# A change to a kernel

A Trainium2 kernel in raw Bass. Each change is traced through the code before it is run; then its result is given, and at the end why.

## The inputs

The reference program's inputs, by name, type and shape:

~~~text
x: float32 [2048, 64]
adj: int32 [2048, 2048]
L0_gnn_W: float32 [64, 64]
L0_gnn_a: float32 [128, 1]
L1_gnn_W: float32 [64, 64]
L1_gnn_a: float32 [128, 1]
L2_gnn_W: float32 [2, 64, 64]
L2_gnn_lin_w: float32 [2, 128, 32]
L2_gnn_lin_b: float32 [2, 32]
L2_gnn_attn: float32 [2, 32, 1]
L2_gnn_mlp_w: float32 [192, 64]
L2_gnn_mlp_b: float32 [64]
L3_gnn_w_k: float32 [64, 8]
L3_gnn_w_q: float32 [64, 8]
~~~

## The kernel

This version passes the check below. Parts that the changes do not touch are left out, as marked.

~~~python
import math
from contextlib import ExitStack
import concourse.bass as bass
from concourse import mybir
P = 128
N = 2048
F = 64
NB = N // P
CH = 1024
NCH = N // CH
CB = CH // P
HB = CB // 2
BANK = 512
U = 4
GAT = 4
# ... lines 16 to 18 left out
WIN = 32
# ... lines 20 to 22 left out
SPAN = WIN * EXPS * 128 * (1 - 2.0 ** -12)
SLOPE = 0.2
FIX = GAT
REACH = 8.1
LEAN = 5.5 * 128
PARTS = 3
KR = PARTS * PARTS * EMB
# ... lines 30 to 32 left out
for _name, _width in (("ident", P), ("center", P), ("pick", 2), ("wt", GAT * 2 * (F + 2)),
                      ("half", 2), ("win", WIN), ("wTt", GAT * P), ("av", GAT * 2), ("lwT", 2 * P), ("atv", 2),
# ... lines 35 to 41 left out
def program(nc, xT_d, cst_d, late_d, adjT_d, out_d):
# ... lines 43 to 46 left out
    with ctx:
        def sb(name, shape, dt=f32):
            return ctx.enter_context(nc.sbuf_tensor(name, shape, dt))
        def ps(name, shape):
            return ctx.enter_context(nc.psum_tensor(name, shape, f32))
        def sem(name):
            return ctx.enter_context(nc.semaphore(name))
# ... lines 54 to 61 left out
        aB = sb("aB", [P, N])
        KQ = wB[:].bitcast(bf16).rearrange("p (c t n) -> p c t n", c=NCH, t=2)
        accf = aB
        row3 = sb("row3", [PARTS, CH], bf16)
# ... lines 66 to 73 left out
        ident, center, pick = const("ident"), const("center"), const("pick")
        wt = const("wt").rearrange("p (l k) -> p l k", l=GAT)
        wt4 = const("wt").rearrange("p (l h f) -> p l h f", l=GAT, h=2)
        half = const("half")
        mw = const("mw").rearrange("p (t f) -> p t f", t=3)
        wkq, mb, win = const("wkq"), const("mb"), const("win")
        restore = const("restore")
        wTt = const("wTt")[0:F].rearrange("p (l k) -> p l k", l=GAT)
        av = const("av")[0:F].rearrange("p (l t) -> p l t", l=GAT)
        lwT = const("lwT")[0:32].rearrange("p (l k) -> p l k", l=2)
        atv, lbv = const("atv")[0:32], const("lbv")[0:32]
# ... lines 85 to 90 stand in the diff
        mhalf = sb("mhalf", [P, CB])
        lnS = sb("lnS", [P, 1])
        cb = sb("cb", [P, 2])
        x = sb("x", [P, NCH, BANK])
        xq = sb("xq", [P, NCH, BANK])
        hq = sb("hq", [P, NCH, BANK])
        g = sb("g", [P, NCH, BANK])
        h0 = sb("h0", [P, NCH, BANK])
        h1 = sb("h1", [P, NCH, BANK])
        sS = sb("sS", [P, BANK])
        pS = big[:, 5 * N:5 * N + CH].bitcast(f32)
# ... lines 102 to 107 left out
        sq = sb("sq", [P, NCH, BANK])
        Wh = [sb(f"Wh{k}", [P, NB, F]) for k in range(2)]
        level = sb("level", [P, NB, WIN], bf16)
        gridz = sb("gridz", [P, NB, WIN])
        code = gridz[:].rearrange("p b w -> p (b w)")
        uv = [sb(f"uv{k}", [P, NB, 2]) for k in range(2)]
        v8 = [sb(f"v8{k}", [P, NB]) for k in range(2)]
        v2 = [sb(f"v2{k}", [P, NB]) for k in range(2)]
        vext = sb("vext", [P, 2])
        rowx = sb("rowx", [2, 1])
        diag2 = sb("diag2", [2, 2])
        rng = sb("rng", [P, 4])
        wsq = sb("wsq", [F, FIX])
        normsq = sb("normsq", [P, FIX])
        norm = sb("norm", [P, FIX])
        bound = sb("bound", [P, FIX])
        step = sb("step", [P, FIX])
# ... lines 125 to 130 stand in the diff
        rr = sb("rr", [P, NB])
        ff = sb("ff", [P, NB])
        ffk = sb("ffk", [P, NB])
        wS = sb("wS", [P, CB])
        r1 = sb("r1", [P, CB])
        r2 = sb("r2", [P, CB])
        w3 = sb("w3", [P, NB, PARTS], bf16)
        kq = sb("kq", [P, CB, 2, EMB])
        kqr = sb("kqr", [P, CB, 2, EMB])
        parts = sb("parts", [P, CB, 2, PARTS, EMB], bf16)
        Kst = sb("Kst", [P, CB, KPAD], bf16)
# ... lines 142 to 149 left out
        X = [ps(f"X{k}", [P, CH]) for k in range(2)]
        PROD = [ps(f"PROD{k}", [P, BANK]) for k in range(2)]
        S = ps("S", [P, BANK])
        M = ps("M", [P, BANK])
# ... lines 154 to 163 left out
        consts = sem("consts")
# ... lines 165 to 181 left out
        wrow_ready = sem("wrow_ready")
        wB_psum = sem("wB_psum")
        wB_ready = sem("wB_ready")
# ... lines 185 to 190 left out
        level_ready = sem("level_ready")
        nv_param = sem("nv_param")
        wsquare_ready = sem("wsquare_ready")
        reachsq_ready = sem("reachsq_ready")
        reach_ready = sem("reach_ready")
        wsq_ready = sem("wsq_ready")
        norm_psum = sem("norm_psum")
        normsq_ready = sem("normsq_ready")
        norm_ready = sem("norm_ready")
        top_psum = sem("top_psum")
# ... lines 201 to 206 stand in the diff
        p_free = sem("p_free")
        p_added = sem("p_added")
        prod_done = sem("prod_done")
        s_copied = sem("s_copied")
        p_copied = sem("p_copied")
        sum_psum = sem("sum_psum")
        rec_ready = sem("rec_ready")
        rec_psum = sem("rec_psum")
        om_ready = sem("om_ready")
        t_ready = sem("t_ready")
# ... lines 217 to 244 left out
        q_psum = sem("q_psum")
        z_ready = sem("z_ready")
        zT_psum = sem("zT_psum")
        y_ready = sem("y_ready")
        out_ready = sem("out_ready")
        TURN = [(PROD[0], PROD[1]), (M, PROD[1])]
        LOWER = [(M, S), (M, PROD[1])]
        LAG = 5
        back = [X[0][:, BANK:CH], M[:]]
        ADD_BEHIND = ({3: (1,), 6: (4,), 8: (5,), 12: (10,)}, {3: (1,), 5: (2, 3), 7: (4,)})
# ... lines 255 to 261 stand in the diff
            return ((0, 1, 4, 5, 10), (0, 1, 2, 3, 4))[c_all % NCH]
        def first_sum(c_all):
            return next(k for k in range(1, NB, 2) if k not in added(c_all))
        def added_by(c_all, k):
            return ADDS * (c_all - 1) + max(added(c_all).index(k), 1)
        def kept(c, k):
            return att[c][:, (k + CB) % NB if c == 0 else k, :]
        def blocks(c, hh):
            return slice(CB * c + HB * hh, CB * c + HB * (hh + 1))
# ... lines 271 to 279 stand in the diff
            return (X[1][:, 0:BANK] if n % 2 == 0 else M, EB[n % 2])[hh]
        def slot(n):
            return stage[:, SLOT_OF[n], :] if SLOT_OF[n] < 8 else aB[:, CH:N].bitcast(i32)
        def uses(n):
            return sum(1 for m in range(n + 1) if SLOT_OF[m] == SLOT_OF[n])
        def by_dve(n):
            return n < NB and n % 3 == 0
        def copies_by_dve(n):
            return sum(1 for m in range(n + 1) if by_dve(m))
        def copies_by_act(n):
# ... lines 290 to 294 left out
        def feat(hh):
            return slice(F * hh, F * (hh + 1))
        def cols(c):
            return slice(c * CH, (c + 1) * CH)
        def half_cols(c, hh):
            return slice(c * CH + hh * BANK, c * CH + (hh + 1) * BANK)
# ... lines 301 to 308 left out
                        sp.wait_ge(adj8_dve, copies_by_dve(held[-1]))
                b = n % NB
                sp.dma_start(slot(n), adjT_d[b * P:(b + 1) * P, cols(n // NB)]).then_inc(ld_adj[SLOT_OF[n]], 16)
            sp.dma_start(late[:], late_d).then_inc(ld_late, 16)
            for c in range(NCH):
                sp.wait_ge(out_ready, c + 1)
                sp.dma_start(out_d[c], x[:, c, :]).then_inc(st_out, 16)
            sp.wait_ge(st_out, 16 * NCH)
        @block.gpsimd
        def _(pool):
# ... lines 319 to 324 stand in the diff
            pool.memset(Kst[:], 0.0).then_inc(consts, 1)
            pool.wait_ge(consts, N_C)
            n_root = [0]
            def inverse_root(dst, src):
                n_root[0] += 1
                pool.wait_ge(var_ready, n_root[0])
                pool.tensor_tensor(dst, src, mhalf[:], ALU.pow).then_inc(r_ready, 1)
            def below_one(c):
                pool.tensor_scalar(xq[:, c, :], x[:, c, :], -1.0, None, ALU.add).then_inc(xq_ready, 1)
            def mix_terms(c):
                pool.wait_ge(h0_ready, c + 1)
                pool.tensor_scalar(xq[:, c, :], h0[:, c, :], SLOPE, -(1 - SLOPE), ALU.mult, ALU.add).then_inc(xq_ready, 1)
# ... lines 337 to 341 left out
            pool.tensor_tensor(norm[:], normsq[:], mhalf[:, 0:FIX], ALU.pow).then_inc(norm_ready, 1)
# ... lines 343 to 358 left out
        def _(act):
            act.dma_start(cst[:], cst_d).then_inc(ld_c, 16)
            act.wait_ge(consts, N_C)
            def square(n):
                act.wait_ge(d_psum, n + 1)
                act.activation(sq[:, n % 2, :], centred(n)[:], ACT.Square).then_inc(sq_ready, 1)
            def w_row(n):
                act.wait_ge(wrow_psum, n + 1)
                act.activation(row3[:], EB[n % 2][:].bitcast(bf16)[0:PARTS, :], ACT.Copy).then_inc(wrow_ready, 1)
            def w_broadcast(n):
                c = n % 2
                act.wait_ge(wB_psum, n + 1)
                for hh in range(2):
                    act.activation(wB[:, half_cols(c, hh)], row_bank(n, hh)[:], ACT.Copy).then_inc(wB_ready, 1)
# ... lines 373 to 381 stand in the diff
                if t >= U:
                    act.wait_ge(p_free, (t - U) // 2 + 1)
                    if (t - U) % NB in added((t - U) // NB):
                        act.wait_ge(p_added, added_by((t - U) // NB, (t - U) % NB))
                    if (t - U) % NB >= NB - 2:
                        act.wait_ge(prod_done, (t - U) // NB + 1)
                act.activation(prob[:, t % U, :], X[t % 2][:], ACT.Exp, bias=v2[l % 2][:, k:k + 1]).then_inc(p_ready, 1)
            def sum_copy(l, c):
                act.wait_ge(p_free, (NCH * l + c + 1) * NB // 2)
                act.activation(sS[:], S[:], ACT.Copy).then_inc(s_copied, 1)
                act.wait_ge(prod_done, NCH * l + c + 1)
                act.activation(pS, PROD[c][:], ACT.Copy).then_inc(p_copied, 1)
            def elu_exp(l, c):
# ... lines 395 to 398 left out
                elif 5 <= n <= 6:
                    act.wait_ge(h_ready, n - 4)
                elif n == 7:
# ... lines 402 to 404 left out
                else:
                    ins = act.activation(eo, om, ACT.Exp, bias=lnS[:, 0:1])
# ... lines 407 to 422 left out
            def adjacency8(n):
                b, part = n % NB, cols(n // NB)
                act.wait_ge(adj_ready, n + 1)
                act.activation(adj[:, b, part], nadj[:, b, part], ACT.Identity, bias=1.0,
# ... lines 427 to 429 left out
            w_row(0)
            w_broadcast(0)
            adjacency8(4)
            adjacency8(5)
            w_row(1)
            w_broadcast(1)
            for n in range(7, NB):
                if not by_dve(n):
                    adjacency8(n)
            for l in range(GAT):
# ... lines 440 to 446 stand in the diff
                if l:
                    w_row(2 * l + 1)
                for k in range(NB):
                    exponential(l, 0, k)
                    if l == 0 and k % 2 and k < 12:
                        adjacency8(NB + 3 + k)
                        adjacency8(NB + 4 + k)
                    if l == 0 and k == 13:
# ... lines 455 to 460 stand in the diff
                    exponential(l, 1, k)
                    if k == 1:
                        sum_copy(l, 0)
                    if k == 6:
                        elu_exp(l, 0)
                    if k == 11 and l < 2:
                        square(2 * l + 2)
                    if k == 11 and l == 3:
                        square(2 * GAT - 2)
                    if k == 13 and l == 3:
# ... lines 471 to 479 left out
            def stored(c, k):
                s = NB * c + k
                act.wait_ge(s_ready, s + 1)
                act.activation(kept(c, k), X[s % 2][:], ACT.Copy).then_inc(s_stored, 1)
            def lower_row(c):
                act.wait_ge(low_psum, c + 1)
                for b in range(2):
                    act.activation(accf[:, half_cols(c, b)], LOWER[c][b][:], ACT.Copy).then_inc(low_ready, 1)
# ... lines 488 to 495 left out
            def reciprocal_copy(c):
                act.wait_ge(rowrec_psum, c + 1)
                act.activation(recB[c], (M, X[0])[c][:, 0:BANK], ACT.Copy).then_inc(recB_ready, 1)
# ... lines 499 to 505 left out
            square(2 * GAT - 1)
# ... lines 507 to 536 left out
        def _(pe):
            pe.wait_ge(consts, N_C)
# ... lines 539 to 547 left out
            for l in range(GAT):
# ... lines 549 to 552 left out
            def repeat(bank_of, count):
                for _ in range(count):
                    pe.matmul(bank_of[:, 0:BANK], bigI[:], nadj[:, 0, 0:BANK], start=True, stop=True)
            def centre(n):
# ... lines 557 to 559 left out
                elif n % 2 == 0:
# ... lines 561 to 593 left out
            def w_rows(n):
                c = n % 2
                pe.wait_ge(w3_ready, n + 1)
                for b in range(CB):
                    last = pe.transpose(EB[c][:].bitcast(bf16)[0:PARTS, b * P:(b + 1) * P], w3[:, CB * c + b, :], identb[:])
                last.then_inc(wrow_psum, 1)
            def w_broadcast(n):
                c = n % 2
                pe.wait_ge(wrow_ready, n + 1)
                for hh in range(2):
                    last = pe.matmul(row_bank(n, hh)[:], ones3[:], row3[:, hh * BANK:(hh + 1) * BANK], start=True, stop=True)
# ... lines 605 to 610 stand in the diff
                    last = pe.matmul(EB[c][feat(hh), bb * P:(bb + 1) * P], col, ident, start=True, stop=True)
                last.then_inc(rb_psum, 1)
            def reach_row():
                pe.wait_ge(vext_ready, 1)
                pe.wait_ge(p_copied, 5)
                pe.transpose(PROD[0][0:2, 0:P], vext[:], ident).then_inc(vrow_psum, 1)
            def reach_spread():
                pe.wait_ge(diag_ready, 1)
                pe.matmul(PROD[0][:, 0:2], onef2[:], diag2[:], start=True, stop=True).then_inc(range_psum, 1)
            def early_levels(l, lo, hi):
                pe.wait_ge(level_ready, 2 * l)
                pe.wait_ge(wh_ready, 2 * (2 * l + 1))
                for jb in range(lo, hi):
                    for q in range(4):
                        pe.matmul(M[WIN * q:WIN * (q + 1), :], level[:, jb, :],
                                  adj[:, jb, q * BANK:(q + 1) * BANK], start=jb == 0, stop=False)
            def top_levels(l):
                pe.wait_ge(level_ready, 2 * l + 1)
                pe.wait_ge(wB_ready, 2 * (2 * l + 1))
                for jb in range(CB if l else 0, NB):
                    if l == 0:
                        chunk_levels(0, jb)
                        continue
                    for q in range(4):
                        last = pe.matmul(M[WIN * q:WIN * (q + 1), :], level[:, jb, :],
                                         adj[:, jb, q * BANK:(q + 1) * BANK], start=jb == 0, stop=jb == NB - 1)
                if l:
                    last.then_inc(top_psum, 1)
                if l == 2:
                    root_broadcast(0)
                elif l:
                    repeat(X[0], 4)
# ... lines 643 to 649 stand in the diff
                else:
                    pe.wait_ge(adj8_act, copies_by_act(NB * c + jb))
                for q in range(2 * c, 2 * c + 2):
                    last = pe.matmul(M[WIN * q:WIN * (q + 1), :], level[:, jb, :],
# ... lines 654 to 663 stand in the diff
            def mask(l, c, k):
                t = NB * (NCH * l + c) + k
                pe.wait_ge(x_written, t + 1)
                for hh in range(2):
                    for side in range(2):
                        last = pe.matmul(X[t % 2][feat(side), hh * BANK:(hh + 1) * BANK], bigI[:, feat(side)],
                                         nadj[:, k, half_cols(c, hh)], start=False, stop=True, skip_group_check=True)
                last.then_inc(x_masked, 1)
            def products(l, c, k):
                t = NB * (NCH * l + c) + k
                pe.wait_ge(p_ready, t + 1)
                for hh in range(2):
                    last = pe.matmul(PROD[c][feat(hh), :], Wh[l % 2][:, k, :], prob[:, t % U, hh * BANK:(hh + 1) * BANK],
# ... lines 677 to 681 left out
            def sums(l, c, k):
# ... lines 683 to 690 left out
                for strip in range(4):
                    tile, hh = t - 1 + strip // 2, strip % 2
                    src = acc[c] if tile == t - 1 and k - 1 in added(c_all) else prob[:, tile % U, :]
                    last = pe.matmul(S[32 * strip:32 * strip + 32, :], onesf[:, 0:32],
                                     src[:, hh * BANK:(hh + 1) * BANK], start=k == first_sum(c_all),
# ... lines 696 to 751 left out
            pe.matmul(X[1][:, 0:FIX], onesf[0:F, 0:1].broadcast_to([F, P]), wsq[:], start=True,
                      stop=True).then_inc(norm_psum, 1)
            for n in range(NCH):
                features(n)
            for n in range(NCH):
                w_rows(n)
                w_broadcast(n)
            for l in range(GAT):
                top_levels(l)
                if l:
                    w_rows(2 * l + 1)
                repeat(M, 17 if l else 8)
# ... lines 764 to 770 stand in the diff
                    for p in range(NB // 2):
                        k = 2 * p
                        if p == 0 and l == 2:
                            pe.wait_ge(h0_ready, c + 1)
                        if c and p == NB // 2 - 1:
                            pe.wait_ge(p_ready, NB * (NCH * l + c + 1))
                            sums(l, c, k + 1)
                            products(l, c, k)
                            total(l, 1)
                            products(l, c, k + 1)
                            continue
                        if l == 0 and c == 0:
                            products(0, 0, k)
                            products(0, 0, k + 1)
                            if p == 6:
                                shift_products(0, 2, 4)
# ... lines 787 to 793 left out
                                mask(0, 1, 0)
                                mask(0, 1, 1)
                            continue
                        for i in range(2):
                            products(l, c, k + i)
                            if p < NB // 2 - 1:
                                mask(l, c, k + 2 + i)
                            else:
                                mask(l, 1, i)
                        sums(l, c, k + 1)
# ... lines 804 to 810 stand in the diff
                            total(l, 0)
                        if p == 1:
                            reciprocal_rows(l, 0)
                        if l < 2:
                            if p == 4:
                                centre(2 * l + 2)
                            if p == 5:
                                variances(2 * l + 2)
                        if l < 3:
                            if p == 2 and l == 2:
# ... lines 821 to 837 left out
                if l == 3:
                    repeat(X[0], 2)
# ... lines 840 to 842 left out
                if l < 2:
# ... lines 844 to 851 left out
                    repeat(X[0], 2)
                if l == 2:
# ... lines 854 to 857 left out
                    repeat(X[0], 4)
            def score(s):
# ... lines 860 to 862 left out
                for hh in range(2):
                    pe.matmul(X[s % 2][:, hh * BANK:(hh + 1) * BANK], bigI[:], nadj[:, jb, half_cols(c, hh)],
                              start=True, stop=False)
                for hh in range(2):
                    last = pe.matmul(X[s % 2][:, hh * BANK:(hh + 1) * BANK],
                                     KQ[0:KPAD, jb // CB, 1, (jb % CB) * P:(jb % CB + 1) * P],
                                     KQ[0:KPAD, c, 0, hh * BANK:(hh + 1) * BANK], start=False, stop=True)
# ... lines 870 to 882 left out
            def propagate(out, c, src, jb):
                for hh in range(2):
                    last = pe.matmul(out[feat(hh), :], src[:, jb, :], kept(c, jb)[:, hh * BANK:(hh + 1) * BANK],
# ... lines 886 to 892 left out
            def row_totals(c):
                pe.wait_ge(rowsum_ready, c + 1)
                for bb in range(HB):
                    last = pe.matmul((M, X[0])[c][:, 2 * bb:2 * bb + 2], sT[:, bb * P:(bb + 1) * P],
                                     ident[:, F - 1::F], start=True, stop=True)
                last.then_inc(rowsum_psum, 1)
            def spread_totals(c):
                pe.wait_ge(rowrec_ready, c + 1)
                for b in range(CB):
                    hh, bb = b % 2, b // 2
                    col = rec8[:, b:b + 1].broadcast_to([P, F])
                    last = pe.matmul((M, X[0])[c][feat(hh), bb * P:(bb + 1) * P], col, ident, start=True, stop=True)
                last.then_inc(rowrec_psum, 1)
            def turn(n):
# ... lines 907 to 909 left out
                for bb in range(HB):
                    rows = z[n % 2][:, bb * P:(bb + 1) * P]
                    if n < NCH:
                        last = pe.matmul(back[n % 2][:, bb * P:(bb + 1) * P], rows, restore, start=True, stop=True)
                    else:
                        last = pe.transpose(back[n % 2][:, bb * P:(bb + 1) * P], rows, ident)
# ... lines 916 to 965 left out
            for q in range(1, 4):
                for c in range(NCH):
                    n = NCH * q + c
                    for jb in range(NB):
# ... lines 970 to 977 left out
                        last = propagate(PROD[c] if q % 2 == 0 else X[1][:, c * BANK:(c + 1) * BANK], c, Y[(q + 1) % 2], jb)
# ... lines 979 to 989 left out
        def _(dve):
            steps = [0]
            def link(ins):
                steps[0] += 1
                ins.then_inc(dve_step, 1)
                dve.wait_ge(dve_step, steps[0])
# ... lines 996 to 1000 left out
            def split(src, dst):
                link(dve.tensor_copy(dst[0], src))
                link(dve.tensor_tensor(r1[:], src, dst[0], ALU.subtract))
                link(dve.tensor_copy(dst[1], r1[:]))
                link(dve.tensor_tensor(r2[:], r1[:], dst[1], ALU.subtract))
# ... lines 1006 to 1009 left out
            def variance(n):
                c = n % 2
                dve.wait_ge(var_psum, n + 1)
                dve.tensor_scalar(var[:, CB * c:CB * (c + 1)].rearrange("p (h b) -> p h b", h=2),
                                  sums_of(n)[:, 300:300 + CB].rearrange("p (b h) -> p h b", h=2), 1.0 / F, 1e-5,
                                  ALU.mult, ALU.add).then_inc(var_ready, 1)
# ... lines 1016 to 1019 left out
            def features(n):
# ... lines 1021 to 1025 left out
                for i in range(2):
                    raw = feature_block(n, i)[:, :, :, F:F + 2]
                    if lf < 3:
                        scale = quarter(rr, c, i).unsqueeze(3).broadcast_to([P, 2, 2, 2])
                        link(dve.tensor_tensor(dst[:, :, i, :, :], raw, scale, ALU.mult))
                    else:
                        link(dve.tensor_copy(dst[:, :, i, :, :], raw))
            def feature_rows(n, i):
# ... lines 1034 to 1036 left out
                if lf < 3:
                    scale = quarter(rr, c, i).unsqueeze(3).broadcast_to([P, 2, 2, F])
                    ins = dve.tensor_tensor(dst, raw, scale, ALU.mult)
# ... lines 1040 to 1042 left out
            def row_parts(n):
                lf, c = n // 2, n % 2
                u = uv[lf % 2][:, CB * c:CB * (c + 1), 0]
                if lf < 2:
                    link(dve.tensor_scalar(wS[:], u, -(1 - SLOPE), None, ALU.mult))
                else:
                    link(dve.tensor_scalar(wS[:], u, cb[:, lf - 2:lf - 1], -(1 - SLOPE), ALU.add, ALU.mult))
                signal(split(wS[:], [w3[:, CB * c:CB * (c + 1), k] for k in range(PARTS)]), w3_ready, n + 1)
            def value_levels(l):
# ... lines 1052 to 1054 left out
                dve.tensor_scalar(v8[par][:], v, 1 - SLOPE, None, ALU.mult)
                dve.tensor_scalar(v2[par][:], v, SLOPE, None, ALU.mult)
            def block_levels(l, lo, hi):
                v = uv[l % 2][:, lo:hi, 1]
                link(dve.scalar_tensor_tensor(gridz[:, lo:hi, :], v.unsqueeze(2).broadcast_to([P, hi - lo, WIN]),
                                              istep[:, l:l + 1], win.unsqueeze(1).broadcast_to([P, hi - lo, WIN]),
                                              ALU.mult, ALU.add))
                dve.tensor_scalar(level[:, lo:hi, :].bitcast(i16), gridz[:, lo:hi, :], 0.0, float(TOP), ALU.max,
                                  ALU.min).then_inc(level_ready, 1)
            def reach_maximum():
                dve.wait_ge(wsquare_ready, 1)
                link(dve.tensor_reduce(rowsq[:], g[:].rearrange("p c (b f) -> p (c b) f", f=F), AX.X, ALU.add))
                dve.tensor_reduce(vext[:, 0:1], rowsq[:], AX.X, ALU.max)
                dve.tensor_reduce(vext[:, 1:2], rowsq[:], AX.X, ALU.max).then_inc(vext_ready, 1)
            def reach_diagonal():
                dve.wait_ge(vrow_psum, 1)
                link(dve.tensor_reduce(rowx[:], PROD[0][0:2, 0:P], AX.X, ALU.max))
                dve.tensor_scalar(diag2[:], ident[0:2, 0:2], rowx[:], None, ALU.mult).then_inc(diag_ready, 1)
            def reach_square():
                dve.wait_ge(range_psum, 1)
                dve.tensor_scalar(rng[:, 0:1], PROD[0][:, 0:1], 1e-30, None, ALU.max).then_inc(reachsq_ready, 1)
            def reach_bound():
                dve.wait_ge(reach_ready, 1)
                link(dve.tensor_tensor(reach[:], reach[:], rng[:, 0:1], ALU.mult))
                link(dve.tensor_scalar(reach[:], reach[:], (1 - SLOPE) * 1.001 / REACH, SLOPE, ALU.mult, ALU.add))
                link(dve.tensor_scalar(bound[:, 3:4], bound[:, 3:4], reach[:], None, ALU.mult))
                link(dve.tensor_scalar(step[:, 3:4], bound[:, 3:4], 2.0 / SPAN, None, ALU.mult))
                link(dve.reciprocal(istep[:, 3:4], step[:, 3:4]))
# ... lines 1083 to 1088 stand in the diff
                dve.tensor_tensor(wsq[:], dst, dst, ALU.mult).then_inc(wsq_ready, 1)
            def weight_norms():
                dve.wait_ge(norm_psum, 1)
                dve.tensor_scalar(normsq[:], X[1][:, 0:FIX], 1e-30, None, ALU.max).then_inc(normsq_ready, 1)
            def value_bounds():
                dve.wait_ge(norm_ready, 1)
                link(dve.tensor_tensor(bound[:], norm[:], normsq[:], ALU.mult))
                link(dve.tensor_scalar(bound[:], bound[:], REACH, None, ALU.mult))
                link(dve.tensor_scalar(step[:], bound[:], 2.0 / SPAN, None, ALU.mult))
                link(dve.reciprocal(istep[:], step[:]))
# ... lines 1099 to 1104 stand in the diff
                                  ALU.min).then_inc(code_ready, 1)
            def low_rows(l, c, hh):
# ... lines 1107 to 1124 stand in the diff
                c_all = NCH * l + c
                t = NB * c_all + k
                dve.wait_ge(p_ready, t + 1)
                if k == 1:
                    ins = dve.tensor_tensor(acc[c], prob[:, (t - 1) % U, :], prob[:, t % U, :], ALU.add)
                else:
                    dve.wait_ge(p_added, added_by(c_all, k) - 1)
                    ins = dve.tensor_tensor(acc[c], acc[c], prob[:, t % U, :], ALU.add)
                ins.then_inc(p_added, 1)
            def reciprocals(l, c):
                n = NCH * l + c
                dve.wait_ge(sum_psum, n + 1)
                dve.reciprocal(rec8[:], EA[c][:, 0:CB]).then_inc(rec_ready, 1)
            def falling(l, c):
# ... lines 1139 to 1141 left out
                dve.scalar_tensor_tensor(om, pS, 0.0, EA[c][:], ALU.min, ALU.mult).then_inc(om_ready, 1)
            def rising(l, c):
                dve.wait_ge(rec_psum, NCH * l + c + 1)
                dve.wait_ge(p_copied, NCH * l + c + 1)
                signal(dve.scalar_tensor_tensor(rp, pS, 0.0, EA[c][:], ALU.max, ALU.mult), rp_ready, NCH * l + c + 1)
            def shifted(l, c):
                n = NCH * l + c
                s = 1.0 if l < 2 else 1 - SLOPE
                dve.wait_ge(xq_ready, min(n, 4 + c) + 1)
                signal(dve.scalar_tensor_tensor(tb, rp, s, xq[:, c, :], ALU.mult, ALU.add), t_ready, n + 1)
            def activated(l, c):
                n = NCH * l + c
                dve.wait_ge(e_ready, n + 1)
                ins = dve.tensor_tensor((x, x, h1)[l][:, c, :], tb, eo, ALU.add)
                if l < 2:
                    signal(ins, x_new, n + 1)
                else:
                    signal(ins, h_ready, n - 3)
            def input_rows(c):
                dve.wait_ge(rb_psum, c + 1)
                signal(dve.tensor_tensor(h0[:, c, :], g[:, c, :], EB[c][:], ALU.mult), h0_ready, c + 1)
            def mlp_rows(c):
                dve.wait_ge(ld_late, 16)
                dve.wait_ge(mlp_psum, c + 1)
                ins = dve.scalar_tensor_tensor(x[:, c, :], EB[c][:], mb, x[:, c, :], ALU.add, ALU.add)
                signal(ins, x_new, 2 * 2 + c + 1)
            def norms(c):
                dve.wait_ge(kq_psum, c + 1)
                dve.wait_ge(r_ready, 7 + 2 * c)
                b = slice(CB * c, CB * (c + 1))
                link(dve.tensor_tensor(var[:, b].rearrange("p (h b) -> p h b", h=2),
                                       EB[c][:, 0:CB].rearrange("p (b h) -> p h b", h=2),
                                       rr[:, b].rearrange("p (h b) -> p h b", h=2), ALU.mult))
                link(dve.tensor_tensor(var[:, b], var[:, b], rr[:, b], ALU.mult))
                dve.tensor_scalar(var[:, b], var[:, b], 1e-24, None, ALU.max).then_inc(var_ready, 1)
            def keys_scaled(c):
                dve.wait_ge(r_ready, 8 + 2 * c)
                b = slice(CB * c, CB * (c + 1))
                link(dve.tensor_tensor(ff[:, b], ff[:, b], rr[:, b], ALU.mult))
                link(dve.tensor_scalar(ffk[:, b], ff[:, b], 1.0 / math.sqrt(EMB), None, ALU.mult))
# ... lines 1182 to 1185 left out
                dve.tensor_tensor(new[:, :, :, 0, :], raw[:, :, :, 0:EMB], spread(ffk), ALU.mult)
                link(dve.tensor_tensor(new[:, :, :, 1, :], raw[:, :, :, EMB:], spread(ff), ALU.mult))
            def keys_split(c):
                link(dve.tensor_copy(parts[:, :, :, 0, :], kq[:]))
                link(dve.tensor_tensor(kqr[:], kq[:], parts[:, :, :, 0, :], ALU.subtract))
                link(dve.tensor_copy(parts[:, :, :, 1, :], kqr[:]))
                link(dve.tensor_tensor(kqr[:], kqr[:], parts[:, :, :, 1, :], ALU.subtract))
                link(dve.tensor_copy(parts[:, :, :, 2, :], kqr[:]))
                if c:
                    dve.wait_ge(kT_psum, c)
                Ks = Kst[:, :, 0:KR].rearrange("p n (a r) -> p n a r", a=PARTS)
                Qs = Qst[:, :, 0:KR].rearrange("p n (a b e) -> p n a b e", a=PARTS, b=PARTS)
                for t in range(PARTS):
# ... lines 1199 to 1201 left out
            def first_rows(c):
                dve.wait_ge(y0_psum, c + 1)
                b = slice(CB * c, CB * (c + 1))
# ... lines 1205 to 1208 left out
                dve.tensor_tensor(new, old, scale, ALU.mult).then_inc(y0_ready, 1)
            dve.wait_ge(consts, N_C)
            dve.wait_ge(ld_c, 16)
            dve.tensor_copy(identb[:], ident).then_inc(dve_const, 1)
            dve.tensor_scalar(bigI[:], ident, BIG, None, ALU.mult).then_inc(dve_const, 1)
# ... lines 1214 to 1217 left out
            for hh in range(2):
                dve.tensor_copy(wt4[feat(hh), :, hh, F:F + 2],
                                M[feat(hh), 16:16 + 2 * GAT].rearrange("p (l t) -> p l t", l=GAT)).then_inc(prep_ready, 1)
            weight_squares()
            dve.memset(Qst[:], 0.0).then_inc(dve_const, 1)
            def mask_words(n):
                dve.wait_ge(ld_adj[SLOT_OF[n]], 16 * uses(n))
                dve.tensor_scalar(nadj[:, n % NB, cols(n // NB)], slot(n), 0, -1.0, ALU.is_gt, ALU.add).then_inc(adj_ready, 1)
# ... lines 1226 to 1250 left out
            for l in range(GAT):
# ... lines 1252 to 1256 left out
                    for i in range(2):
                        feature_rows(2 * l + 1, i)
                    if l < 3:
                        shifted(l - 1, 1)
                if l == 0:
                    for n in range(NB - 1, NB + 2):
                        mask_words(n)
                top_codes(l + 2 if l else 1, slice(0, P if l else P // 2))
                if l == 0:
                    for n in range(NB + 2, NB + 4):
# ... lines 1267 to 1279 stand in the diff
                        if k <= 10:
                            for n in range(NB + (5 if k > 1 else 4) + k, NB + 6 + (k if k else -1)):
                                mask_words(n)
                        if k == 13:
                            top_codes(2, slice(P // 2, P))
                        if k == NB - 1:
                            for hh in range(2):
                                target_first(0, 1, hh)
                                target_second(0, 1, hh)
                        continue
                    for i in ADD_BEHIND[0].get(k, ()):
# ... lines 1291 to 1298 stand in the diff
                    exponents(l, 1, k)
                    for i in ADD_BEHIND[1].get(k, ()):
                        accumulate(l, 1, i)
                    if k == 4:
                        reciprocals(l, 0)
                    if k == 5:
                        falling(l, 0)
                    if k == 6:
                        rising(l, 0)
                    if l == 2:
                        if k == 1:
                            reach_maximum()
                        if k == 8:
                            reach_diagonal()
                        if k == 11:
                            reach_square()
                        if k == 14:
# ... lines 1316 to 1321 stand in the diff
                    if l < 2:
                        if k == 13:
                            clip(2 * l + 2)
                        if k == 15:
                            variance(2 * l + 2)
                    if l == 3:
                        if k == 11:
                            mlp_rows(0)
                        if k == 13:
                            clip(6)
# ... lines 1332 to 1349 left out
                if l == 2:
                    activated(l, 1)
# ... lines 1352 to 1356 left out
            def maxima(c, k):
                s = NB * c + k
                dve.wait_ge(s_stored, s + 1)
                if k:
                    ins = dve.tensor_tensor(accf[:, cols(c)], accf[:, cols(c)], kept(c, k), ALU.max)
# ... lines 1362 to 1364 left out
            def column_max(c):
                dve.wait_ge(maxT_psum, c + 1)
                for b in range(2):
                    ins = dve.tensor_reduce(vm[:, HB * b:HB * (b + 1)], TURN[c][b][:].rearrange("p (b n) -> p b n", b=HB),
                                            AX.X, ALU.max)
                link(ins)
                signal(dve.tensor_scalar(vm[:], vm[:], -1.0, None, ALU.mult), vm_ready, c + 1)
            def lowered(c, k):
                dve.wait_ge(low_ready, 2 * (c + 1))
                dve.tensor_tensor(kept(c, k), kept(c, k), accf[:, cols(c)], ALU.add).then_inc(s_lowered, 1)
            def row_reciprocals(c):
# ... lines 1376 to 1378 left out
                dve.reciprocal(rec8[:], (M, X[0])[c][:, 0:CB]).then_inc(rowrec_ready, 1)
            def scaled(n):
# ... lines 1381 to 1387 left out
                src = PROD[c][:] if q % 2 == 0 else X[1][:, c * BANK:(c + 1) * BANK]
                ins = dve.tensor_tensor(z[n % 2], src, recB[c], ALU.mult)
                signal(ins, z_ready, n + 1)
                if q % 2:
                    coef = (0.5, 1.0 / 6.0)[q // 2]
                    ins = dve.scalar_tensor_tensor(x[:, c, :], z[n % 2], coef, x[:, c, :], ALU.mult, ALU.add)
                    if q == 3:
                        ins.then_inc(out_ready, 1)
                    else:
                        link(ins)
            def restored(c):
                dve.wait_ge(restored_psum, c + 1)
                signal(dve.tensor_tensor(x[:, c, :], x[:, c, :], S[:], ALU.add), x_restored, c + 1)
# ... lines 1401 to 1424 left out
            for k in range(NB):
# ... lines 1426 to 1428 left out
                if k == 12:
                    scaled(0)
            restored(0)
            row_reciprocals(1)
            for n in range(1, 4 * NCH):
                scaled(n)
                if n == 1:
                    restored(1)
def kernel(**inputs):
# ... lines 1438 to 1444 left out
    def put(name, value, rows=slice(None)):
        to, table = (late, LATE) if name in LATE else (cst, CONST)
        at, width = table[name]
        to[rows, at:at + width] = value
# ... lines 1449 to 1454 left out
    for hh in range(2):
        rows = slice(F * hh, F * (hh + 1))
        wide = np.zeros((F, GAT, 2, F + 2), dtype=np.float32)
        wide[:, :, hh, 0:F] = w.transpose(1, 0, 2)
        put("wt", wide.reshape(F, -1), rows)
        both = np.zeros((F, 3, 2, F), dtype=np.float32)
        both[:, :, hh, :] = a["L2_gnn_mlp_w"].reshape(3, F, F).transpose(1, 0, 2)
        put("mw", both.reshape(F, -1), rows)
        pair = np.zeros((F, 2, 2 * EMB), dtype=np.float32)
        pair[:, hh, :] = np.concatenate([a["L3_gnn_w_k"], a["L3_gnn_w_q"]], axis=1)
        put("wkq", pair.reshape(F, -1), rows)
        put("half", np.arange(2) == hh, rows)
        put("mb", a["L2_gnn_mlp_b"].reshape(F, 1), rows)
    restore = np.eye(P)
    for hh in range(2):
# ... lines 1470 to 1472 left out
    put("win", LOW + SPAN / 2 - np.arange(WIN) * (EXPS * 128))
    wT = w.transpose(2, 0, 1)
    put("wTt", np.concatenate([wT, wT], axis=2).reshape(F, -1), slice(0, F))
    av = np.zeros((F, GAT, 2), dtype=np.float32)
    for l, name in enumerate(("L0_gnn_a", "L1_gnn_a")):
        av[:, l, :] = a[name].reshape(2, F).T
    put("av", av.reshape(F, -1), slice(0, F))
    put("lwT", a["L2_gnn_lin_w"].transpose(2, 0, 1).reshape(32, -1), slice(0, 32))
    put("atv", a["L2_gnn_attn"][:, :, 0].T, slice(0, 32))
    put("lbv", a["L2_gnn_lin_b"].T, slice(0, 32))
    arrays = {
        "xT": a["x"].reshape(NCH, 2, BANK, F).transpose(0, 1, 3, 2).reshape(NCH, P, BANK),
# ... lines 1485 to 1492 left out
    out = nc.dram_tensor("out", (NCH, P, BANK), mybir.dt.float32, kind="ExternalOutput").ap()
# ... lines 1494 to 1496 left out
    return outT.reshape(NCH, 2, F, BANK).transpose(0, 1, 3, 2).reshape(N, F)
~~~

## The check

Each version is built for the chip and then run in the instruction-level simulator with its race detector on. The run must end, and the outputs must be finite and agree with the reference within bounds. A version can fail by a data race, a semaphore race, a deadlock, NaN or inf, wrong values, a read of memory that it has not written, or a refusal by the build. The simulator fills memory that was never written with NaN and refuses most reads of bytes that still belong to an earlier tile.

## Change 1, to the kernel above

~~~diff
--- before.py
+++ after.py
@@ -85,6 +85,9 @@
         identb = sb("identb", [P, P], bf16)
         bigI = sb("bigI", [P, P], bf16)
         ones3 = sb("ones3", [PARTS, P], bf16)
+        minus3 = sb("minus3", [PARTS, P], bf16)
+        cFull = sb("cFull", [P, P])
+        cLow = sb("cLow", [P, P])
         onesf = sb("onesf", [P, F])
         onef2 = sb("onef2", [2, P])
         c16 = sb("c16", [P, P])
@@ -125,6 +128,7 @@
         istep = sb("istep", [P, FIX])
         nvs = sb("nvs", [P, GAT])
         nvb = sb("nvb", [P, GAT])
+        nvb2 = sb("nvb2", [P, GAT])
         rowsq = sb("rowsq", [P, NB])
         reach = sb("reach", [P, 1])
         var = sb("var", [P, NB])
@@ -201,6 +205,10 @@
         code_ready = sem("code_ready")
         nv_psum = sem("nv_psum")
         nv_ready = sem("nv_ready")
+        c_scaled = sem("c_scaled")
+        first_psum = sem("first_psum")
+        first_minus = sem("first_minus")
+        first_low = sem("first_low")
         x_written = sem("x_written")
         x_masked = sem("x_masked")
         p_ready = sem("p_ready")
@@ -255,7 +263,7 @@
         ADDS = 4
         SLOT_OF = [n % SLOTS for n in range(NB)] + [(7, 8, 4, 5, 6)[j % 5] for j in range(NB)]
         block = ctx.enter_context(nc.Block())
-        N_C = 7
+        N_C = 8
         def added(c_all):
             if c_all == 0:
                 return ()
@@ -271,9 +279,11 @@
         def bank(c, hh):
             return (EA, EB)[hh][c]
         def shift_bank(l, q):
-            if l == 0 and q >= 2:
+            if q >= 2:
                 return (PROD[1], M)[q - 2][:]
-            return X[q // 2][:, (q % 2) * BANK:(q % 2 + 1) * BANK]
+            return X[0][:, q * BANK:(q + 1) * BANK]
+        def shift_count(l, q):
+            return q + 1 if l == 0 else 2 * l + q + 1
         def row_bank(n, hh):
             if n < NCH:
                 return bank(n % 2, hh)
@@ -319,6 +329,7 @@
             pool.memset(onesf[:], 1.0).then_inc(consts, 1)
             pool.memset(mhalf[:], -0.5).then_inc(consts, 1)
             pool.memset(ones3[:], 1.0).then_inc(consts, 1)
+            pool.memset(minus3[:], -1.0).then_inc(consts, 1)
             pool.memset(onef2[:], 1.0).then_inc(consts, 1)
             pool.memset(c16[:], 2.0 ** -16).then_inc(consts, 1)
             pool.memset(lnS[:], math.log(1 - SLOPE)).then_inc(consts, 1)
@@ -373,9 +384,14 @@
             def shift_rows(l, lo, hi):
                 act.wait_ge(nv_param, 1 + l // 3)
                 for q in range(lo, hi):
-                    act.wait_ge(nv_psum, 4 * l + q + 1)
+                    act.wait_ge(nv_psum, shift_count(l, q))
                     act.activation(aB[:, q * BANK:(q + 1) * BANK], shift_bank(l, q),
                                    ACT.Identity, bias=nvb[:, l:l + 1], scale=nvs[:, l:l + 1]).then_inc(nv_ready, 1)
+            def first_low_rows(l):
+                for hh in range(2):
+                    act.wait_ge(first_psum, 4 * (l - 1) + hh + 1)
+                    act.activation(aB[:, half_cols(0, hh)], X[1][:, hh * BANK:(hh + 1) * BANK], ACT.Identity,
+                                   bias=nvb2[:, l:l + 1]).then_inc(first_low, 1)
             def exponential(l, c, k):
                 t = NB * (NCH * l + c) + k
                 act.wait_ge(x_masked, t + 1)
@@ -440,7 +456,10 @@
                 if l == 0:
                     adjacency8(NB)
                     adjacency8(NB + 1)
-                shift_rows(l, 0, 4 if l else 2)
+                if l:
+                    first_low_rows(l)
+                else:
+                    shift_rows(0, 0, 2)
                 if l == 0:
                     adjacency8(NB + 2)
                     adjacency8(NB + 3)
@@ -455,6 +474,8 @@
                         shift_rows(0, 2, 4)
                     if k == 3 and l:
                         w_broadcast(2 * l + 1)
+                    if k == 5 and l:
+                        shift_rows(l, 2, 4)
                     if k == 14 and l == 2:
                         feature_squares()
                 for k in range(NB):
@@ -605,6 +626,8 @@
                 last.then_inc(wB_psum, 1)
             def root_broadcast(c):
                 pe.wait_ge(wB_ready, 2 * (4 + c + 1))
+                if c:
+                    pe.wait_ge(nv_ready, shift_count(2, 2))
                 for b in range(CB):
                     hh, bb = b // HB, b % HB
                     col = rr[:, CB * c + b:CB * c + b + 1].broadcast_to([P, F])
@@ -643,7 +666,10 @@
                 else:
                     for hh in range(2):
                         repeat(X[1][:, hh * BANK:(hh + 1) * BANK], 1)
-                shift_products(l, 0, 4 if l else 2)
+                if l:
+                    first_targets(l)
+                else:
+                    shift_products(0, 0, 2)
             def chunk_levels(c, jb):
                 if by_dve(NB * c + jb):
                     pe.wait_ge(adj8_dve, copies_by_dve(NB * c + jb))
@@ -654,10 +680,24 @@
                                      adj[:, jb, q * BANK:(q + 1) * BANK], start=jb == 0, stop=jb == NB - 1)
                 if jb == NB - 1:
                     last.then_inc(top_psum, 1)
+            def first_targets(l):
+                pe.wait_ge(wrow_ready, 2 * l + 1)
+                for hh in range(2):
+                    last = pe.matmul(X[1][:, hh * BANK:(hh + 1) * BANK], minus3[:], row3[:, hh * BANK:(hh + 1) * BANK],
+                                     start=True, stop=False)
+                last.then_inc(first_minus, 1)
+                pe.wait_ge(first_minus, l)
+                pe.wait_ge(c_scaled, l)
+                pe.wait_ge(code_ready, l + 2)
+                for t, scaled in ((1, cLow), (0, cFull)):
+                    for hh in range(2):
+                        rows = slice(WIN * hh, WIN * (hh + 1))
+                        pe.matmul(X[t][:, hh * BANK:(hh + 1) * BANK], scaled[rows, :], code[rows, :],
+                                  start=t == 0, stop=True).then_inc(first_psum, 1)
             def shift_products(l, lo, hi):
                 pe.wait_ge(code_ready, l + 2 if l or lo else 1)
                 if lo:
-                    pe.wait_ge(wB_ready, 4)
+                    pe.wait_ge(wB_ready, 4 * (l + 1))
                 for q in range(lo, hi):
                     rows = slice(WIN * q, WIN * (q + 1))
                     pe.matmul(shift_bank(l, q), c16[rows, :], code[rows, :], start=True, stop=True).then_inc(nv_psum, 1)
@@ -764,7 +804,8 @@
                 if l == 0:
                     chunk_levels(1, 0)
                     chunk_levels(1, 1)
-                pe.wait_ge(nv_ready, 4 * (l + 1) if l else 2)
+                if l == 0:
+                    pe.wait_ge(nv_ready, 2)
                 mask(l, 0, 0)
                 mask(l, 0, 1)
                 for c in range(NCH):
@@ -804,7 +845,9 @@
                         if c == 0:
                             if p == 0 and l:
                                 w_broadcast(2 * l + 1)
-                            if p == 2 and l == 2:
+                            if p == 2:
+                                shift_products(l, 2, 4)
+                            if p == 3 and l == 2:
                                 root_broadcast(1)
                             continue
                         if p == 0:
@@ -1083,6 +1126,14 @@
                 dve.tensor_scalar(nvs[:, 3:4], step[:, 3:4], -1.0, None, ALU.mult)
                 signal(dve.scalar_tensor_tensor(nvb[:, 3:4], step[:, 3:4], float(LOW * WIN + LEAN), bound[:, 3:4],
                                                 ALU.mult, ALU.add), nv_param, 2)
+                offset_parts(slice(3, 4))
+            def offset_parts(part):
+                link(dve.tensor_scalar(nvb2[:, part], nvb[:, part], SLOPE, None, ALU.mult))
+            def scaled_ones(l):
+                if l > 1:
+                    dve.wait_ge(first_psum, 4 * (l - 1))
+                dve.tensor_scalar(cFull[:], c16[:], nvs[:, l:l + 1], None, ALU.mult)
+                dve.tensor_scalar(cLow[:], c16[:], nvs[:, l:l + 1], SLOPE, ALU.mult, ALU.mult).then_inc(c_scaled, 1)
             def weight_squares():
                 dve.wait_ge(prep_ready, 3)
                 dst = wt4[0:F, 0:FIX, 0, F + 1:F + 2].rearrange("p l t -> p (l t)")
@@ -1099,6 +1150,7 @@
                 dve.tensor_scalar(nvs[:, 0:FIX], step[:], -1.0, None, ALU.mult)
                 signal(dve.scalar_tensor_tensor(nvb[:, 0:FIX], step[:], float(LOW * WIN + LEAN), bound[:], ALU.mult,
                                                 ALU.add), nv_param, 1)
+                offset_parts(slice(0, FIX))
             def top_codes(n, rows):
                 dve.wait_ge(top_psum, n)
                 dve.tensor_scalar(code[rows, :], M[rows, :].bitcast(i32), float(LOW * 2 ** 16), float(TOP * 2 ** 16), ALU.max,
@@ -1107,18 +1159,24 @@
                 return sq[:, hh, :] if l == 0 and c == 0 else tbuf[:, hh * BANK:(hh + 1) * BANK]
             def target_first(l, c, hh):
                 b = half_cols(c, hh)
-                dve.wait_ge(nv_ready, 4 * l + 2 * c + hh + 1)
+                dve.wait_ge(nv_ready, shift_count(l, 2 * c + hh))
                 dve.wait_ge(wB_ready, 2 * (2 * l + c) + hh + 1)
                 link(dve.scalar_tensor_tensor(low_rows(l, c, hh), aB[:, b], SLOPE, wB[:, b], ALU.mult, ALU.subtract))
             def target_second(l, c, hh):
                 b = half_cols(c, hh)
                 link(dve.tensor_tensor(aB[:, b], aB[:, b], low_rows(l, c, hh), ALU.min))
+            def first_rows_of(l, hh):
+                b = half_cols(0, hh)
+                dve.wait_ge(first_psum, 4 * (l - 1) + 2 + hh + 1)
+                dve.wait_ge(first_low, 2 * (l - 1) + hh + 1)
+                link(dve.scalar_tensor_tensor(aB[:, b], X[0][:, hh * BANK:(hh + 1) * BANK], nvb[:, l:l + 1], aB[:, b],
+                                              ALU.add, ALU.min))
             def exponents(l, c, k):
                 t = NB * (NCH * l + c) + k
+                if k == 0 and c == 0 and l:
+                    dve.wait_ge(wB_ready, 4 * l + 2)
                 if k >= 2 or c:
                     dve.wait_ge(p_ready, t - 1)
-                elif k == 1:
-                    dve.wait_ge(nv_ready, 4 * (l + 1) if l else 2)
                 dve.scalar_tensor_tensor(X[t % 2][:], wB[:, cols(c)], v8[l % 2][:, k:k + 1], aB[:, cols(c)], ALU.max,
                                          ALU.add).then_inc(x_written, 1)
             def accumulate(l, c, k):
@@ -1267,13 +1325,14 @@
                         mask_words(n)
                 if l == 2:
                     input_rows(0)
-                if l == 1:
-                    activated(l - 1, 1)
                 if l:
                     row_parts(2 * l + 1)
                 for hh in range(2):
-                    target_first(l, 0, hh)
-                    target_second(l, 0, hh)
+                    if l:
+                        first_rows_of(l, hh)
+                    else:
+                        target_first(l, 0, hh)
+                        target_second(l, 0, hh)
                 for k in range(NB):
                     exponents(l, 0, k)
                     if l == 0:
@@ -1291,8 +1350,8 @@
                         accumulate(l, 0, i)
                     if k in (5, 9, 11, 13):
                         (target_second if k in (9, 13) else target_first)(l, 1, k // 10)
-                    if k == 1 and l == 2:
-                        activated(1, 1)
+                    if k == 1 and l in (1, 2):
+                        activated(l - 1, 1)
                     if k == 11 and l == 2:
                         input_rows(1)
                 for k in range(NB):
@@ -1316,6 +1375,8 @@
                             reach_bound()
                     if k == 7:
                         shifted(l, 0)
+                    if l < 3 and k == 15:
+                        scaled_ones(l + 1)
                     if l < 3:
                         if k == 8:
                             activated(l, 0)
~~~

### Trace

**Step 1. The diff, hunk by hunk.**
- SBUF: `minus3` [3,128] bf16, `cFull` and `cLow` [128,128] fp32, `nvb2` [128,4].
- Semaphores: `c_scaled`, `first_psum`, `first_minus`, `first_low`.
- `N_C` 7 to 8, with a Pool memset of `minus3`.
- `shift_bank`: q 2 and 3 are PROD[1] and M in every layer. `shift_count` is new.
- ACT: `shift_rows` counts with `shift_count`; `first_low_rows` writes `aB` chunk 0 from X[1]. `shift_rows(l, 2, 4)` moves after exponential k == 5.
- PE: `root_broadcast(1)` gets an `nv_ready` wait and moves to p == 3. `first_targets` writes X[1] and X[0]. `shift_products(l, 2, 4)` moves to p == 2 of chunk 0. The `nv_ready` wait before the first masks is kept only for l == 0.
- DVE: `offset_parts`, `scaled_ones`, `first_rows_of`; changed waits in `target_first` and `exponents`; `activated(0, 1)` moves to k == 1; `scaled_ones(l + 1)` at k == 15 of chunk 1.

**Step 2. Constants and operands.** The incrementing memsets are onesf, mhalf, ones3, minus3, onef2, c16, lnS and Kst: 8, equal to `N_C`. Growth is 256 + 512 + 512 + 16 bytes per partition, small; the total cannot be formed. `minus3` and `row3` are both bf16 with 3 partitions; `cLow` and `code` are fp32 with 32 rows each. Each output is 512 fp32 columns, one bank.

**Step 3. Do the new values agree?** Old chunk 0: a = nvs·s + nvb, then min(a, 0.2·a − w). New X[1] is −w + 0.2·nvs·s, and ACT adds `nvb2` = 0.2·nvb. X[0] is nvs·s, and DVE adds nvb and takes the min. The algebra is the same. The group in X[1] opens with `start=True` on each bank and adds with `start=False`; X[0] opens with `start=True`.

**Step 4. Who writes `cFull`, `cLow` and `nvb2`?** `scaled_ones(1)` runs at l = 0, chunk 1, k = 15, before `pe.wait_ge(c_scaled, 1)` can pass. `scaled_ones(2)` waits for `first_psum` 4, when `first_targets(1)` has finished reading. For l = 3, `reach_bound` at k = 14 rewrites nvs and nvb column 3 and calls `offset_parts`; `scaled_ones(3)` follows at k = 15. ACT reads `nvb2` behind `first_psum`, which lies behind `c_scaled`. These writes precede the reads.

**Step 5. Counts of `first_psum` and `first_low`.** At l = 1, X[1] gives 1 and 2, X[0] gives 3 and 4. ACT waits for `4*(l-1)+hh+1`, 1 and 2; DVE for 3 and 4, and `first_low` 1 and 2. At l = 3 the numbers are 9, 10, then 11, 12. They match.

**Step 6. Is `row3` overwritten under `first_targets`?** ACT's `w_row(2l+1)` waits for `wrow_psum`, which PE raises in `w_rows(2l+1)` after `top_levels(l)`. The Trainium skill's TensorE page states that matmuls complete in program order, so the reads of `row3` are over. Whether all of X[1] is free before the earlier minus matmul depends partly on lines that are left out. No finding rests on it.

**Step 7. Counts of `nv_psum` and `nv_ready`.** Layer 0 gives 4 of each. Later layers give 2 each: l = 1 waits 5 and 6, l = 2 waits 7 and 8, l = 3 waits 9 and 10. `first_low_rows` raises `first_low`, not `nv_ready`. The arithmetic holds, and `nv_ready` 5 can come only from `shift_rows(1, 2, 4)`.

**Step 8. Are the banks free for the moved shift?** `shift_products(l, 2, 4)` waits for `wB_ready` 4(l+1), so both copies of `w_broadcast(2l+1)` are finished, the M bank among them. ACT makes them at k = 3, before its shift at k = 5. PE produced them at p = 0. That wait is satisfiable.

**Step 9. Can the moved shift be reached in time? Layer 1, chunk 0, run by hand.**
Here t = 32 + k. PE issues masks 0 and 1 before the loop. At p = 0 it issues products 0, mask 2, products 1, mask 3, then `sums` and `w_broadcast(3)`. At p = 1 it issues masks 4 and 5. At p = 2, k = 4, it issues products 4, `mask(1, 0, 6)`, products 5, `mask(1, 0, 7)`, `sums(1, 0, 5)`, and only then `if p == 2: shift_products(l, 2, 4)`.
`mask(1, 0, 6)` begins with `pe.wait_ge(x_written, t + 1)`, t = 38, so it needs 39.
`x_written` rises only in `exponents`. After k = 5 it is 32 + 6 = 38. The 39th increment is `exponents(1, 0, 6)`.

**Step 10. What does DVE do between k = 5 and k = 6?** After `exponents(1, 0, 5)` comes the unchanged line `if k in (5, 9, 11, 13):`, which at k = 5 picks `target_first(1, 1, 0)`. Its first line is now `dve.wait_ge(nv_ready, shift_count(l, 2 * c + hh))`, that is `shift_count(1, 2)` = 2 + 2 + 1 = 5. The queue cannot pass this wait to reach `exponents(1, 0, 6)`.

**Step 11. What does ACT do?** After exponential k = 5 it enters `shift_rows(1, 2, 4)` and waits for `nv_psum` 5. `nv_psum` stands at 4 after layer 0; the fifth increment is the matmul at the end of PE's p = 2.

The cycle is then:
- DVE waits for `nv_ready` 5, from ACT.
- ACT waits for `nv_psum` 5, from PE.
- PE waits for `x_written` 39 at `mask(1, 0, 6)`, from DVE.

**Step 12. Does anything open the cycle?** Layer 0 takes the separate branch with `shift_products(0, 2, 4)` at p == 6 and ends in `continue`, so it adds nothing to the 4. Before the change all four shifts of layer 1 preceded the first masks, so the DVE wait at k = 5 was already met. `mask` is one pair ahead of `products`, so p = 2 needs x tiles 6 and 7. A shift at p = 1 would not have needed them; p = 2 does. No other increment of these three semaphores is visible on the path, and each has a count that pins its sole producer.

**Step 13. The remaining places.** `root_broadcast(1)` waits for `nv_ready` 7 at p = 3 of layer 2, which is never reached. The moved `activated(0, 1)` at k = 1 comes before the stall; its e_ready producer on ACT is partly left out. The new wait `wB_ready` 4l + 2 in `exponents` is already met by `top_levels`.

**Step 14. Weighing.** The cycle of steps 9 to 11 is fixed by program order on three queues and holds on every schedule. The X[1] reuse of step 6 comes earlier but is only a question behind unseen lines. The forecast is a hang in layer 1, chunk 0, with DVE at k = 5, ACT after exponential 5 and PE at mask 6.

Verdict before the run: it deadlocks (chance of passing: 3 in 100).

### Result

The version deadlocked.

~~~text
DeadlockException: Deadlock detected!
simulate(): machine quiescent with 40 timeline(s) still parked — deadlock:
  core 0 I-114: parked on SemWait { wait: SyncWait { sync_type: semaphore, id: 205, ant_name: Some("out_ready"), wait_mode: sem_ge_imm, wait_value: Some(1), wait_reg: None }, receive_overhead_ns: 0 }
  core 0 I-146: parked on SemWait { wait: SyncWait { sync_type: semaphore, id: 128, ant_name: Some("var_ready"), wait_mode: sem_ge_imm, wait_value: Some(5), wait_reg: None }, receive_overhead_ns: 35 }
  core 0 I-1704: parked on SemWait { wait: SyncWait { sync_type: semaphore, id: 160, ant_name: Some("x_written"), wait_mode: sem_ge_imm, wait_value: Some(39), wait_reg: None }, receive_overhead_ns: 29 }
[cut]
~~~

## Trying a fix

Steps 9 to 11 found this fault. The message's I-114 and I-146 wait for `out_ready` 1 and `var_ready` 5; its third line is PE's wait for `x_written` 39 in `mask(1, 0, 6)`. The rest is cut. The moved shift belongs at p == 1, behind masks 4 and 5.

~~~diff
--- before.py
+++ after.py
@@ -846,5 +846,5 @@
                             if p == 0 and l:
                                 w_broadcast(2 * l + 1)
-                            if p == 2:
+                            if p == 1:
                                 shift_products(l, 2, 4)
                             if p == 3 and l == 2:
~~~

At p == 1 PE needs `x_written` 38 at most, which `exponents(1, 0, 5)` gives before DVE waits for `nv_ready` 5. The `wB_ready` 8 wait rests on ACT's k == 3, also reachable. Counts and memory stay the same, and layers 2 and 3 follow the same order. The risk is a fault hidden so far: a reuse of PROD[1] or M behind left-out lines, or the rounding of the scaled products. A pass is likely. Chance of passing: 82 in 100.

The patched version passed the check.

The run confirms the forecast for the simulator; the patched version was not run on a chip. The patch cures the fault: the producer now precedes masks 6 and 7, and the change's split shift stays. PE now waits for `wB_ready` 4(l + 1) one pair earlier, before products 4. The risk named behind left-out lines did not show.

## Why change 1 failed

The rule comes from the code: waits placed in program order on three queues form a closed cycle, which no schedule can open. In the original kernel the same k == 5 gate was safe, because all four shifts and PE's wait for `nv_ready` came before mask 0.

A chip would hang too. The Trainium skill's page on debugging hangs lists unsatisfiable semaphore waits among the usual causes.

The trace in hindsight. The forecast of a hang was right. Steps 9 to 11 decided it, and they hold. The wait for 39 is in the uncut part of the message; the DVE and ACT waits are not.

Step 6 left the reuse of X[1] open behind unprinted lines, and step 13 left the `e_ready` producer of the moved `activated` open. The patched version keeps both pieces of code and passes the check, which settles them for the simulator only. Step 12 had already noted that a shift at p = 1 would not need tiles 6 and 7.

To carry over. When a producer is moved into a software-pipelined loop, write down for each queue the last tile issued before its wait, including masks issued one pair ahead. Then check that the consumer's wait comes after the tile that the producer's queue must first receive.
